# A change to a kernel

A Trainium2 kernel in raw Bass. Each change is traced through the code before it is run; then its result is given, and at the end why.

## The inputs

The reference program's inputs, by name, type and shape:

~~~text
x: float32 [1250, 512]
src: int32 [40000]
dst: int32 [40000]
edge_attr_32: float32 [40000, 32]
edge_attr_4: float32 [40000, 4]
L0_gnn_W_pre0: float32 [128, 128]
L0_gnn_b_pre0: float32 [128]
L0_gnn_W_pre1: float32 [128, 128]
L0_gnn_W_nd0: float32 [128, 128]
L0_gnn_b_nd0: float32 [128]
L0_gnn_W_nd1: float32 [128, 128]
L0_gnn_W_g1: float32 [256, 256]
L0_gnn_b_g1: float32 [256]
L0_gnn_W_g2: float32 [256, 256]
L0_gnn_b_g2: float32 [256]
L0_gnn_W_f1: float32 [32, 32]
L0_gnn_W_f2: float32 [32, 512]
L0_gnn_W_s1: float32 [384, 32]
L0_gnn_W_s2: float32 [32, 512]
L0_gnn_W_o0: float32 [128, 128]
L0_gnn_b_o0: float32 [128]
L0_gnn_W_o1: float32 [128, 128]
L0_ffn_router_w: float32 [8, 512]
L0_ffn_router_b: float32 [8]
L0_ffn_fc1_w: float32 [8, 2048, 512]
L0_ffn_fc1_b: float32 [8, 2048]
L0_ffn_fc2_w: float32 [8, 512, 1024]
L0_ffn_fc2_b: float32 [8, 512]
~~~

## The kernel

This version passes the check below. Parts that the changes do not touch are left out, as marked.

~~~python
from contextlib import ExitStack
import numpy as np
import concourse.bass as bass
from concourse import mybir
F32 = mybir.dt.float32
F32R = mybir.dt.float32r
I32 = mybir.dt.int32
ALU = mybir.AluOpType
ACT = mybir.ActivationFunctionType
N, D, E = 1250, 512, 40000
MUL = 128
G = 10
NG = N // G
EP = 125
EC = E // EP
STEP = 256
STEPS = (E - G) // STEP + G
REC = 38
A_LOC, B_ID, SH, ATTR = 0, 1, 2, 6
RECK = ATTR + 32
HID = 32
ROW = 3 * MUL + 4 * MUL
# ... lines 23 to 29 left out
def wait(eng, sem, value):
    if isinstance(value, int) and value <= 0:
        return
    eng.wait_ge(sem, value)
def prepare(nc, a, keep, scratch):
    with ExitStack() as ctx:
        def sb(name, shape, dt=F32):
            return ctx.enter_context(nc.sbuf_tensor(name, shape, dt))
        def ps(name, shape, dt=F32):
            return ctx.enter_context(nc.psum_tensor(name, shape, dt))
# ... lines 40 to 72 left out
        bpre0 = sb("bpre0", [128, 1])
        bg1 = sb("bg1", [128, 2])
        bg2 = sb("bg2", [128, 2])
# ... lines 76 to 81 stand in the diff
        n1s = sb("n1s", [128, 2, NG])
        n1T = sb("n1T", [128, NG])
        p0T = sb("p0T", [128, NG])
# ... lines 85 to 88 left out
        ps_prefix = ps("ps_prefix", [EP, 2, G])
        ps_xT = ps("ps_xT", [128, 4, NG])
        ps_p0 = ps("ps_p0", [128, NG])
        ps_pre = ps("ps_pre", [NG, 4, MUL])
# ... lines 93 to 98 left out
        w_in = sem("w_in")
        w4_in = sem("w4_in")
# ... lines 101 to 103 left out
        wide_consts = sem("wide_consts")
# ... lines 105 to 114 left out
        split_hi = sem("split_hi")
# ... lines 116 to 125 left out
        tab_hi = sem("tab_hi")
        tab_done = sem("tab_done")
# ... lines 128 to 140 left out
        def _(sp):
            sp.dma_start(a_int[:, :], a["src"].rearrange("(p c) -> p c", p=EP)).then_inc(ab_in, 16)
            sp.dma_start(b_int[:, :], a["dst"].rearrange("(p c) -> p c", p=EP)).then_inc(ab_in, 16)
            sp.dma_start(rec_all[:, :, :], a["rec"].rearrange("(p c) r -> p c r", p=EP)).then_inc(rec_in, 16)
            sp.dma_start(keep["x"][:, :, :], a["x"].rearrange("(g p) d -> p g d", p=NG)).then_inc(x_in, 16)
            sp.wait_ge(zeros_set, 1)
            fill = scratch["sorted"].rearrange("(k p f) r -> k p (f r)", k=FILLS, p=128)
            for i in range(FILLS):
                sp.dma_start(fill[i], zero_fill[:, :]).then_inc(filled, 16)
            sp.wait_ge(rec_done, 2)
            sp.wait_ge(pos_done, 1)
            def stage_pair(r):
                for i in range(2):
                    wait(sp, scattered[i], r * 16 * CH)
                    col = (2 * r + i) * CH
                    sp.dma_start(stage[i][:, :, :], rec_all[:, bass.ds(col, CH), :]).then_inc(staged[i], 16)
                    sp.dma_start(stage_pos[i][:, :], pos_i[:, bass.ds(col, CH)]).then_inc(staged[i], 16)
# ... lines 158 to 161 left out
        def _(pool):
            pool.memset(zero_fill[:, :], 0.0).then_inc(zeros_set, 1)
            pool.memset(keep["half"][:, :], 0.5).then_inc(zeros_set, 1)
            pool.memset(keep["ident"][:, :], 0.0).then_inc(wide_consts, 1)
            pool.memset(onesq[:, :], 1.0).then_inc(wide_consts, 1)
            pool.memset(zeros_e[:, :], 0.0).then_inc(wide_consts, 1)
# ... lines 168 to 178 stand in the diff
                               fill=0.0, base=-1, pattern=[[1, EP]], channel_multiplier=-1).then_inc(consts, 1)
            pool.wait_ge(filled, 16 * FILLS)
            def scatter_pair(r):
# ... lines 182 to 193 left out
        def _(dve):
            done = [0]
            def link(ins):
                done[0] += 1
                ins.then_inc(dve_step, 1)
                dve.wait_ge(dve_step, done[0])
            dve.wait_ge(ab_in, 32)
            link(dve.tensor_copy(a_f[:, :], a_int[:, :]))
            link(dve.tensor_scalar(grp[:, :], a_f[:, :], float(NG), None, ALU.is_ge))
            for g in range(2, G):
                link(dve.scalar_tensor_tensor(grp[:, :], a_f[:, :], float(NG * g), grp[:, :], ALU.is_ge, ALU.add))
            dve.wait_ge(rec_in, 16)
# ... lines 206 to 212 stand in the diff
                link(dve.tensor_tensor_scan(rank[:, g, :], mask[:, :], zeros_e[:, :], 0.0, ALU.add, ALU.add))
            dve.tensor_copy(small[:, 0, :], rank[:, :, EC - 1]).then_inc(totals, 1)
            dve.wait_ge(prefixed, 1)
            link(dve.tensor_scalar(cnt_i[:, 0, :], ps_prefix[:, 1, :], float(STEP - 1), None, ALU.add))
            link(dve.tensor_scalar(cnt_i[:, 1, :], cnt_i[:, 0, :], 8, 8, ALU.logical_shift_right, ALU.logical_shift_left))
            link(dve.tensor_copy(small[:, 1, :], cnt_i[:, 1, :]))
            link(dve.tensor_tensor_scan(small[:, 2, :], small[:, 1, :], zeros_e[:, 0:G], 0.0, ALU.add, ALU.add))
            link(dve.tensor_tensor(small[:, 3, :], small[:, 2, :], small[:, 1, :], ALU.subtract))
            link(dve.scalar_tensor_tensor(small[:, 4, :], small[:, 3, :], -1.0, ps_prefix[:, 0, :], ALU.add, ALU.add))
            for g in range(G):
                dve.scalar_tensor_tensor(rank[:, g, :], rank[:, g, :], small[:, 4, g:g + 1],
                                         zeros_e[:, :], ALU.add, ALU.add).then_inc(dve_step, 1)
                done[0] += 1
                link(dve.tensor_scalar(mask[:, :], grp[:, :], float(g), None, ALU.is_equal))
                if g == 0:
                    link(dve.tensor_tensor(pos[:, :], mask[:, :], rank[:, g, :], ALU.mult))
                else:
                    link(dve.tensor_tensor(picked[:, :], mask[:, :], rank[:, g, :], ALU.mult))
                    link(dve.tensor_tensor(pos[:, :], pos[:, :], picked[:, :], ALU.add))
            dve.tensor_copy(pos_i[:, :], pos[:, :]).then_inc(pos_done, 1)
            link(dve.tensor_scalar(step_f[:, :], step_no[:, :], small[0:1, 3, 1:2], None, ALU.is_ge))
            for g in range(2, G):
# ... lines 235 to 248 stand in the diff
            link(ins)
            for t in range(G):
# ... lines 251 to 253 left out
            link(dve.reciprocal(rstd[:, :], std[:, :]))
# ... lines 255 to 259 left out
            def tile(t):
                xn_t = keep["acc"][:, bass.ds(t, 1), :]
                wait(dve, xT_ps, t)
                dve.tensor_scalar(xs[:, 0:1, :], xn_t[:, :, 0:MUL], 1.0, None, ALU.mult).then_inc(xs_ready, 1)
                dve.tensor_scalar(xs[:, 1:4, :], xn_t[:, :, MUL:D].rearrange("p g (u m) -> p (g m) u", m=3),
                                  1.0, None, ALU.mult).then_inc(xs_ready, 1)
                dve.wait_ge(sq_ready, t + 1)
                dve.tensor_tensor(n1s[:, 0, :], sq[:, 0, :], sq[:, 1, :], ALU.add).then_inc(sq_sum, 1)
# ... lines 268 to 278 stand in the diff
                dve.wait_ge(nd_ps, t + 1)
                dve.tensor_scalar(keep["acc"][:, bass.ds(t, 1), :], ps_nd[:, :, :].rearrange("p a b -> p (a b)").unsqueeze(1),
                                  1.0, None, ALU.mult).then_inc(acc_ready, 1)
            tile(0)
            with dve.Fori(1, G) as t:
                tile(t)
        @block.scalar
        def _(act):
            for dst, src in ((wpre0[:, :], a["L0_gnn_W_pre0"]), (wpre1[:, :], a["L0_gnn_W_pre1"]),
# ... lines 288 to 291 left out
                             (bg1[:, :], a["bg1"]),
                             (bg2[:, :], a["bg2"]),
# ... lines 294 to 310 stand in the diff
                act.activation(xT[:, :, :], ps_xT[:, :, :], ACT.Copy).then_inc(xT_ready, 1)
                act.activation(sq[:, :, :], ps_xT[:, 1:4, :], ACT.Square).then_inc(sq_ready, 1)
                act.wait_ge(n1_sum, t + 1)
                act.activation(n1T[:, :], n1s[:, 1, :], ACT.Sqrt, scale=1.0 / 3.0).then_inc(n1_ready, 1)
# ... lines 315 to 319 left out
                act.wait_ge(tab_done, t + 1)
                wait(act, row_out, 16 * t)
                act.activation(brow[:, 0:3 * MUL], ps_pre[:, 0:3, :].rearrange("p a b -> p (a b)"), ACT.Copy).then_inc(row_pre, 1)
# ... lines 323 to 326 left out
                act.activation(brow[:, 3 * MUL:ROW], ps_nd[:, :, :].rearrange("p a b -> p (a b)"), ACT.Copy).then_inc(row_ready, 1)
                act.wait_ge(row_ready, t + 1)
                act.wait_ge(row_pre, t + 1)
                act.dma_start(scratch["rows"][bass.ds(t * NG, NG), :], brow[:, :]).then_inc(row_out, 16)
            tile(0)
            with act.Fori(1, G) as t:
# ... lines 333 to 335 left out
        def _(pe):
            pe.wait_ge(consts, 2)
# ... lines 338 to 344 stand in the diff
                wait(pe, sq_ready, t)
                for c in range(4):
                    ins = pe.transpose(ps_xT[:, c, :], xs[:, c, :], keep["ident"][0:NG, 0:NG])
# ... lines 348 to 351 left out
                wait(pe, tab_done, t)
# ... lines 353 to 379 left out
                ins.then_inc(nd_ps, 1)
            tile(0)
# ... lines 382 to 388 stand in the diff
        def ps(name, shape, dt=F32):
            return ctx.enter_context(nc.psum_tensor(name, shape, dt))
        def sem(name):
            return ctx.enter_context(nc.semaphore(name))
        rec = [sb(f"rec{k}", [128, 2, REC]) for k in range(U)]
        rows = [sb(f"rows{k}", [128, 2, ROW]) for k in range(U)]
        bidx = [sb(f"bidx{k}", [128, 2], I32) for k in range(U)]
        shs = [sb(f"shs{k}", [128, 2, 4]) for k in range(U)]
        sht = [sb(f"sht{k}", [128, 2, 3]) for k in range(U)]
        oh = [sb(f"oh{k}", [128, 2, NG]) for k in range(U)]
# ... lines 399 to 450 stand in the diff
                wait(pool, S["tile_summed"], 2 * (s - U + 1))
                pool.tensor_tensor(shs[k][:, :, :], rec[k][:, :, SH:SH + 4],
                                   one4[:, :].unsqueeze(1).to_broadcast([128, 2, 4]), ALU.mult).then_inc(S["sh_ready"], 1)
                pool.tensor_copy(bidx[k][:, :], rec[k][:, :, B_ID]).then_inc(S["bidx_ready"], 1)
                pool.wait_ge(S["bidx_ready"], s + 1)
# ... lines 456 to 507 stand in the diff
                    dve.wait_ge(S["a_ready"], 2 * s + t + 1)
                    wait(dve, S["ip_ps"], 2 * s + t - 1)
                    dve.tensor_tensor(prod[:, t, :], ps_a[t][:, :], rows[k][:, t, 0:3 * MUL],
# ... lines 511 to 520 stand in the diff
                dve.wait_ge(S["fs_ready"], 2 * n + 2)
                dve.wait_ge(S["s_ps"], n + 1)
                dve.tensor_tensor(w[:, t, :], ps_s[:, :], fs[:, t, :], ALU.mult).then_inc(S["w_ready"], 1)
                dve.wait_ge(S["x0s_ready"], n + 1)
                dve.scalar_tensor_tensor(dot[:, t, 1, :], x1[:, 1, :], sht[k][:, t, 1:2], dot[:, t, 0, :],
                                         ALU.mult, ALU.add).then_inc(S["dot1_ready"], 1)
                dve.wait_ge(S["w_ready"], n + 1)
                wv = w[:, t, :].rearrange("p (a b u) -> p a b u", a=2, b=2)[:, :, 0, :]
                dve.tensor_tensor(u[:, t, :, :], wv, x0.unsqueeze(1).to_broadcast([128, 2, MUL]),
                                  ALU.mult).then_inc(S["u_ready"], 1)
# ... lines 531 to 547 stand in the diff
                                  ).then_inc(S["feat_ready"], 1)
# ... lines 549 to 592 stand in the diff
                act.activation(soft[:, :], ps_hid[:, :], ACT.Abs).then_inc(S["abs_ready"], 1)
                act.wait_ge(S["abs_ready"], s + 1)
# ... lines 595 to 640 stand in the diff
                    ins = pe.transpose(ps_tr[0:RECK, t, :], rec[k][:, t, 0:RECK], keep["ident"][:, :])
# ... lines 642 to 710 stand in the diff
            return ctx.enter_context(nc.sbuf_tensor(name, shape, dt))
        def sem(name):
# ... lines 713 to 720 left out
def route(nc, a, keep, ctx, x3T, cw, cwT, fb2):
    def sb(name, shape, dt=F32):
        return ctx.enter_context(nc.sbuf_tensor(name, shape, dt))
    def ps(name, shape, dt=F32):
        return ctx.enter_context(nc.psum_tensor(name, shape, dt))
# ... lines 726 to 757 left out
    S = {n: sem(n) for n in names.split()}
    block = ctx.enter_context(nc.Block())
    @block.sync
    def _(sp):
        for dst, src in ((wo0[:, :], a["L0_gnn_W_o0"]), (wo1[:, :], a["L0_gnn_W_o1"]),
# ... lines 763 to 766 left out
            sp.dma_start(dst, src).then_inc(S["w2_in"], 16)
# ... lines 768 to 774 left out
    def _(dve):
        done = [0]
        def link(ins):
            done[0] += 1
            ins.then_inc(S["dve2_step"], 1)
            dve.wait_ge(S["dve2_step"], done[0])
        def linear(t):
# ... lines 782 to 786 left out
            dve.tensor_tensor(x_t[:, :, 0:MUL], ps_o[:, 0:1, :], x_t[:, :, 0:MUL], ALU.add).then_inc(S["x2_ready"], 1)
            x_v = x_t[:, :, MUL:D].rearrange("p g (u m) -> p (g m) u", m=3)
            dve.tensor_tensor(x_v, ps_o[:, 1:4, :], x_v, ALU.add).then_inc(S["x2_ready"], 1)
# ... lines 790 to 903 left out
def experts(nc, a, keep, x3T, cw, cwT, fb2, out):
    FC = FF // 128
    SUB = TOK // NG
    with ExitStack() as ctx:
        def sb(name, shape, dt=F32):
            return ctx.enter_context(nc.sbuf_tensor(name, shape, dt))
        def ps(name, shape, dt=F32):
            return ctx.enter_context(nc.psum_tensor(name, shape, dt))
# ... lines 912 to 914 left out
        w2 = [sb(f"w2_{i}", [128, FC, D]) for i in range(2)]
# ... lines 916 to 922 left out
        S = {n: sem(n) for n in names.split()}
# ... lines 924 to 927 left out
        def _(sp):
            def load(e, i):
                wait(sp, S["y_done"], (e - 1) * CHUNKS * SUB)
                sp.dma_start(w1[i][:, :, :], a["w1t"][bass.ds(e, 1)].rearrange("e (c p) f -> p (e c) f", p=128)).then_inc(w1_in[i], 16)
                sp.dma_start(b1[i][:, :], a["b1"][bass.ds(e, 1)].rearrange("e p f -> p (e f)")).then_inc(w1_in[i], 16)
                sp.dma_start(w2[i][:, :, :], a["w2t"][bass.ds(e, 1)].rearrange("e (c p) d -> p (e c) d", p=128)).then_inc(w2_in[i], 16)
# ... lines 934 to 952 left out
        def _(act):
            def body(e, i, r, c, g):
                for f in range(FC):
                    act.wait_ge(S["h_ps"], g * FC + f + 1)
                    wait(act, S["a_ready"], g * FC + f - 1)
                    if f == 0:
                        act.wait_ge(w1_in[i], 32 * r + 32)
                    act.activation(gate[:, f % 2, :], ps_h[f % 4][:, 0, :], ACT.Silu, bias=b1[i][:, f:f + 1]
                                   ).then_inc(S["gate_ready"], 1)
            loop(act, body)
        @block.vector
        def _(dve):
# ... lines 965 to 968 left out
            def body(e, i, r, c, g):
                for f in range(FC):
                    dve.wait_ge(S["gate_ready"], g * FC + f + 1)
                    wait(dve, S["y_ps"], g * SUB)
                    dve.scalar_tensor_tensor(act_a[:, f, :], ps_h[f % 4][:, 1, :], b1[i][:, FC + f:FC + f + 1],
                                             gate[:, f % 2, :], ALU.add, ALU.mult).then_inc(S["a_ready"], 1)
                for t in range(SUB):
                    dve.wait_ge(S["y_ps"], g * SUB + t + 1)
                    if t == 0:
                        wait(dve, S["y_done"], g * SUB)
                        dve.wait_ge(S["bias_done"], G)
                    x_t = keep["x"][:, bass.ds(c * SUB + t, 1), :].rearrange("p a d -> p (a d)")
                    dve.scalar_tensor_tensor(x_t, ps_y[t][:, :], cw[:, bass.ds(c * SUB + t, 1), bass.ds(e, 1)].rearrange("p a b -> p (a b)"),
                                             x_t, ALU.mult, ALU.add).then_inc(S["y_done"], 1)
            loop(dve, body)
        @block.tensor
        def _(pe):
# ... lines 986 to 990 left out
            def body(e, i, r, c, g):
                pe.wait_ge(w1_in[i], 32 * r + 32)
                for f in range(FC):
                    wait(pe, S["a_ready"], g * FC + f - 3)
                    for h in range(2):
                        for k in range(4):
                            col = h * FF + f * 128
                            ins = pe.matmul(ps_h[f % 4][:, h, :].unsqueeze(1), w1[i][:, k, col:col + 128],
                                            x3T[:, k:k + 1, bass.ds(c * TOK, TOK)], start=(k == 0), stop=(k == 3))
                    ins.then_inc(S["h_ps"], 1)
                pe.wait_ge(w2_in[i], 16 * r + 16)
                pe.wait_ge(S["a_ready"], g * FC + FC)
                for t in range(SUB):
                    wait(pe, S["y_done"], g * SUB + t - 1)
                    for f in range(FC):
                        ins = pe.matmul(ps_y[t][:, :], act_a[:, f, t * NG:(t + 1) * NG], w2[i][:, f, :],
                                        start=(f == 0), stop=(f == FC - 1))
                    ins.then_inc(S["y_ps"], 1)
# ... lines 1009 to 1013 left out
def program(nc, a, out):
    with ExitStack() as ctx:
        keep = {}
        def sb(name, shape, dt=F32):
            keep[name] = ctx.enter_context(nc.sbuf_tensor(name, shape, dt))
        scratch = {"sorted": nc.dram_tensor("sorted_recs", (STEPS * STEP, REC), F32, kind="Internal").ap(),
                   "rows": nc.dram_tensor("node_rows", (N, ROW), F32, kind="Internal").ap()}
        sb("x", [NG, G, D])
        sb("acc", [NG, G, D])
        sb("ident", [128, 128])
        sb("half", [128, 1])
        with ExitStack() as gnn:
# ... lines 1026 to 1038 stand in the diff
        ffn(nc, a, keep, scratch, out)
def kernel(**inputs):
    import concourse.bacc as _bacc
    from concourse.bass_utils import run_bass_kernel_spmd as _run
    i = {k: np.ascontiguousarray(v) for k, v in inputs.items()}
    rec = np.zeros((E, REC), np.float32)
    rec[:, SH:SH + 4] = i["edge_attr_4"]
# ... lines 1046 to 1062 left out
~~~

## The check

Each version is built for the chip and then run in the instruction-level simulator with its race detector on. The run must end, and the outputs must be finite and agree with the reference within bounds. A version can fail by a data race, a semaphore race, a deadlock, NaN or inf, wrong values, a read of memory that it has not written, or a refusal by the build. The simulator fills memory that was never written with NaN and refuses most reads of bytes that still belong to an earlier tile. The race detector takes semaphore waits and drains, with what follows from them, as order. Queue order serves between TensorE's matmuls and transposes, except in the row-tile case below; on another engine it does not order a compute instruction's write after an earlier compute instruction's read, whatever the distance. It also counts as data races, when nothing orders them, two engines on one PSUM bank and 32-partition quadrant, reads included; two matmuls from different row tiles of one tiling mode into one bank and quadrant; and two Pool instructions in which different Q7 cores both read or both write the same 16 partitions, the cores being counted from each operand's start partition. A wait on an engine's compute instruction covers its earlier compute instructions. Most reads of SBUF or PSUM bytes last written under another tensor's name are refused, padding included.

## Change 1, to the kernel above

~~~diff
--- before.py
+++ after.py
@@ -76,6 +76,7 @@
         bnd0 = sb("bnd0", [1, MUL])
         ones_row = sb("ones_row", [1, NG])
         ws1ab = sb("ws1ab", [128, 2, 4, HID])
+        w2_raw = sb("w2_raw", [128, 4 * MUL])
         xs = sb("xs", [NG, 4, MUL])
         xT = sb("xT", [128, 4, NG])
         sq = sb("sq", [128, 3, NG])
@@ -168,11 +169,13 @@
             pool.memset(ones_row[:, :], 1.0).then_inc(wide_consts, 1)
             pool.memset(eps_t[:, :], EPS).then_inc(wide_consts, 1)
             pool.memset(keep["wf1"][:, :, :], 0.0).then_inc(wide_consts, 1)
+            pool.memset(keep["ws1c"][:, :, :], 0.0).then_inc(wide_consts, 1)
+            pool.memset(ws1ab[:, :, :, :], 0.0).then_inc(wide_consts, 1)
             pool.iota(keep["iota"][:, :], [[1, NG]], base=0, channel_multiplier=0,
                       allow_small_or_imprecise_dtypes=True).then_inc(wide_consts, 1)
             pool.iota(step_no[:, :], [[STEP, STEPS]], base=0, channel_multiplier=0,
                       allow_small_or_imprecise_dtypes=True).then_inc(wide_consts, 1)
-            pool.wait_ge(wide_consts, 8)
+            pool.wait_ge(wide_consts, 10)
             pool.affine_select(out=keep["ident"][:, :], in_=keep["ident"][:, :], compare_op=ALU.not_equal,
                                fill=1.0, base=0, pattern=[[-1, 128]], channel_multiplier=1).then_inc(consts, 1)
             pool.affine_select(out=tri[:, :], in_=onesq[:, :], compare_op=ALU.is_ge,
@@ -206,7 +209,7 @@
             dve.scalar_tensor_tensor(rec_all[:, :, A_LOC], grp[:, :], float(-NG), a_f[:, :],
                                      ALU.mult, ALU.add).then_inc(rec_done, 1)
             dve.tensor_copy(rec_all[:, :, B_ID], b_int[:, :]).then_inc(rec_done, 1)
-            dve.wait_ge(wide_consts, 8)
+            dve.wait_ge(wide_consts, 10)
             dve.wait_ge(rec_done, 2)
             for g in range(G):
                 link(dve.tensor_scalar(mask[:, :], grp[:, :], float(g), None, ALU.is_equal))
@@ -235,14 +238,10 @@
                 link(dve.scalar_tensor_tensor(step_f[:, :], step_no[:, :], small[0:1, 3, g:g + 1], step_f[:, :],
                                               ALU.is_ge, ALU.add))
             link(dve.tensor_copy(keep["step_group"][:, :], step_f[:, :]))
-            dve.wait_ge(w4_in, 16 * 8)
-            for w in ("wf2", "ws2"):
-                dve.tensor_copy(keep[w][:, :], keep[w + "_raw"][:, :]).then_inc(split_hi, 1)
-            dve.wait_ge(split_hi, 2)
-            for w in ("wf2", "ws2"):
-                for q in (32, 96):
-                    link(dve.tensor_tensor(keep[w][q:q + 32, :], keep[w + "_raw"][q:q + 32, :],
-                                           keep[w][q:q + 32, :].bitcast(F32), ALU.subtract))
+            dve.wait_ge(w4_in, 16 * 4)
+            dve.tensor_copy(keep["w2"][:, 0, :], w2_raw[:, :]).then_inc(split_hi, 1)
+            dve.wait_ge(split_hi, 1)
+            link(dve.tensor_tensor(keep["w2"][:, 1, :], w2_raw[:, :], keep["w2"][:, 0, :].bitcast(F32), ALU.subtract))
             dve.wait_ge(x_in, 16)
             for t in range(G):
                 ins = dve.bn_stats(stats[:, t, :], keep["x"][:, t, :])
@@ -268,11 +267,11 @@
                 dve.wait_ge(sq_sum, t + 1)
                 dve.tensor_tensor(n1s[:, 1, :], n1s[:, 0, :], sq[:, 2, :], ALU.add).then_inc(n1_sum, 1)
                 dve.wait_ge(pre_ps, t + 1)
-                dve.tensor_scalar(keep["tab_hi"][:, bass.ds(t, 1), :], ps_pre[:, :, :].rearrange("p a b -> p (a b)").unsqueeze(1),
-                                  1.0, None, ALU.mult).then_inc(tab_hi, 1)
+                pre = ps_pre[:, :, :].rearrange("p a b -> p (a b)").unsqueeze(1)
+                tab_t = keep["tab"][:, bass.ds(t, 1), :, :]
+                dve.tensor_scalar(tab_t[:, :, 0, :], pre, 1.0, None, ALU.mult).then_inc(tab_hi, 1)
                 dve.wait_ge(tab_hi, t + 1)
-                dve.tensor_tensor(keep["tab_lo"][:, bass.ds(t, 1), :], ps_pre[:, :, :].rearrange("p a b -> p (a b)").unsqueeze(1),
-                                  keep["tab_hi"][:, bass.ds(t, 1), :].bitcast(F32), ALU.subtract).then_inc(tab_done, 1)
+                dve.tensor_tensor(tab_t[:, :, 1, :], pre, tab_t[:, :, 0, :].bitcast(F32), ALU.subtract).then_inc(tab_done, 1)
                 dve.wait_ge(g_ready, 2 * t + 2)
                 dve.tensor_tensor(xgT[:, :, :], xT[:, 1:4, :], gT[:, 1:2, :].to_broadcast([128, 3, NG]),
                                   ALU.mult).then_inc(xg_ready, 1)
@@ -294,17 +293,17 @@
                              (bnd0[:, :], a["L0_gnn_b_nd0"].rearrange("(c p) -> c p", c=1))):
                 act.dma_start(dst, src).then_inc(w_in, 16)
             w_s1 = a["L0_gnn_W_s1"].rearrange("(c p) k -> c p k", p=MUL)
-            act.wait_ge(wide_consts, 8)
-            for q in range(4):
+            act.wait_ge(wide_consts, 10)
+            for q in range(2):
                 for c in range(2):
-                    act.dma_start(ws1ab[:, c, q, :], w_s1[c]).then_inc(w_in, 16)
-                act.dma_start(keep["ws1c"][:, q, :], w_s1[2]).then_inc(w_in, 16)
+                    act.dma_start(ws1ab[:, c, 2 + q, :], w_s1[c]).then_inc(w_in, 16)
+                act.dma_start(keep["ws1c"][:, 2 + q, :], w_s1[2]).then_inc(w_in, 16)
                 act.dma_start(keep["wf1"][ATTR:RECK, q, :], a["L0_gnn_W_f1"]).then_inc(w_in, 16)
-                act.dma_start(keep["wf2_raw"][32 * q:32 * q + 32, :], a["wf2"]).then_inc(w4_in, 16)
-                act.dma_start(keep["ws2_raw"][32 * q:32 * q + 32, :], a["ws2"]).then_inc(w4_in, 16)
+                act.dma_start(w2_raw[32 * q:32 * q + 32, :], a["wf2"]).then_inc(w4_in, 16)
+                act.dma_start(w2_raw[64 + 32 * q:96 + 32 * q, :], a["ws2"]).then_inc(w4_in, 16)
             act.wait_ge(var_done, 1)
             act.activation(std[:, :], mv[:, :, 1], ACT.Sqrt, bias=eps_t[:, :]).then_inc(std_done, 1)
-            act.wait_ge(w_in, 16 * 26)
+            act.wait_ge(w_in, 16 * 18)
             def tile(t):
                 act.wait_ge(xT_ps, t + 1)
                 wait(act, nd_ps, t)
@@ -338,7 +337,7 @@
             pe.wait_ge(totals, 1)
             pe.matmul(ps_prefix[:, 0, :], tri[:, :], small[:, 0, :], start=True, stop=True)
             pe.matmul(ps_prefix[:, 1, :], onesq[:, :], small[:, 0, :], start=True, stop=True).then_inc(prefixed, 1)
-            pe.wait_ge(w_in, 16 * 26)
+            pe.wait_ge(w_in, 16 * 18)
             def tile(t):
                 pe.wait_ge(xs_ready, 2 * t + 2)
                 wait(pe, xT_ready, t)
@@ -382,7 +381,8 @@
             with pe.Fori(1, G) as t:
                 tile(t)
 def edges(nc, keep, scratch):
-    U = 3
+    U = 4
+    ROUNDS = (STEPS - 3) // U
     with ExitStack() as ctx:
         def sb(name, shape, dt=F32):
             return ctx.enter_context(nc.sbuf_tensor(name, shape, dt))
@@ -399,52 +399,66 @@
         q0s = [sb(f"q0s{k}", [NG, 2, MUL], F32R) for k in range(U)]
         recT = [sb(f"recT{k}", [RECK, 2, 128]) for k in range(U)]
         ohT = [sb(f"ohT{k}", [NG, 2, 128], F32R) for k in range(U)]
+        z = [sb(f"z{k}", [128, 2, 128], F32R) for k in range(U)]
         prod = sb("prod", [128, 2, 3 * MUL])
-        ipT = sb("ipT", [128, 2, 128])
-        soft = sb("soft", [128, 512])
-        ssp = sb("ssp", [128, 512])
-        z = [sb(f"z{k}", [128, 4, 128], F32R) for k in range(U)]
+        ipT = sb("ipT", [128, 3, 2, 128])
+        soft = sb("soft", [128, 256])
+        ssp = sb("ssp", [128, 256])
+        zc = sb("zc", [128, 256], F32R)
         fs = sb("fs", [128, 2, 4 * MUL])
         w = sb("w", [128, 2, 4 * MUL])
         u = sb("u", [128, 2, 2, MUL])
         dot = sb("dot", [128, 2, 3, MUL])
         v3 = sb("v3", [128, 2, 3, MUL])
         feat = sb("feat", [128, 2, 4 * MUL])
+        sqrt3 = sb("inv_sqrt3", [128, 3])
+        one4 = sb("one4", [128, 4])
+        is_lo = sb("is_lo", [128, 1])
+        sign = sb("sign", [128, 1])
         ps_tr = ps("ps_tr", [128, 4, 128])
         ps_a = [ps(f"ps_a{t}", [128, 3 * MUL]) for t in range(2)]
-        ps_ip = ps("ps_ip", [128, 2, 128])
-        ps_hid = ps("ps_hid", [128, 512])
+        ps_ip = ps("ps_ip", [128, 3, 128])
+        ps_hid = ps("ps_hid", [128, 256])
         ps_f = ps("ps_f", [128, 4 * MUL])
         ps_s = ps("ps_s", [128, 4 * MUL])
         ps_sum = ps("ps_sum", [NG, 4 * MUL])
         rec_landed = [sem(f"rec_landed{k}") for k in range(U)]
         rows_landed = [[sem(f"rows_landed{k}_{t}") for t in range(2)] for k in range(U)]
-        names = ("const_set bidx_ready sh_ready oh_ready q0_ready v3_ready z_lo tr_done recT_ready ohT_ready a_ready prod_ready "
-                 "ip_ps ip_ready hid_f hid_done abs_ready exp_ready ln_ready ssp_ready z_hi f_ps fs_ready s_ps "
-                 "w_ready u_ready x0s_ready dot1_ready dot2_ready w4_ready out1_done feat_ready tile_summed acc_done")
+        names = ("const_set bidx_ready sh_ready oh_ready q0_ready v3_ready z_ready tr_done recT_ready ohT_ready "
+                 "a_ready prod_ready ip_ps ip_ready hid_done abs_ready exp_ready ln_ready ssp_ready zc_ready f_ps "
+                 "fs_ready s_ps w_ready u_ready x0s_ready dot1_ready dot2_ready w4_ready out1_done feat_ready "
+                 "tile_summed acc_done")
         S = {n: sem(n) for n in names.split()}
         block = ctx.enter_context(nc.Block())
-        sqrt3 = sb("inv_sqrt3", [128, 3])
-        one4 = sb("one4", [128, 4])
+        def has(s):
+            return not isinstance(s, int) or 0 <= s < STEPS
+        def steps(eng, body):
+            for s in range(U):
+                body(s, s, 0)
+            with eng.Fori(1, ROUNDS) as r:
+                for k in range(U):
+                    body(r * U + k, k, r)
+            for s in range(ROUNDS * U, STEPS):
+                body(s, s % U, s // U)
+        def ahead(k, rnd, n):
+            return (k + n) % U, rnd + (k + n) // U
         @block.sync
         def _(sp):
-            def load(s, k):
+            def load(s, k, rnd):
                 wait(sp, S["tr_done"], s - U + 1)
                 sp.dma_start(rec[k][:, :, :],
                              scratch["sorted"][bass.ds(s * STEP, STEP), :].rearrange("(t p) r -> p t r", p=128)
                              ).then_inc(rec_landed[k], 16)
-            for k in range(U):
-                load(k, k)
-            assert STEPS % U == 1
-            with sp.Fori(1, STEPS // U) as r:
-                for k in range(U):
-                    load(r * U + k, k)
-            load(STEPS - 1, 0)
+            steps(sp, load)
         @block.gpsimd
         def _(pool):
             pool.memset(sqrt3[:, :], 3.0 ** -0.5).then_inc(S["const_set"], 1)
             pool.memset(one4[:, :], 1.0).then_inc(S["const_set"], 1)
-            pool.wait_ge(S["const_set"], 2)
+            for q in range(4):
+                lo = q % 2 == 0
+                pool.memset(is_lo[32 * q:32 * q + 32, :], 1.0 if lo else 0.0).then_inc(S["const_set"], 1)
+                pool.memset(sign[32 * q:32 * q + 32, :], -1.0 if lo else 1.0).then_inc(S["const_set"], 1)
+            pool.wait_ge(S["const_set"], 10)
             def first(s, k, rnd):
                 pool.wait_ge(rec_landed[k], 16 * (rnd + 1))
                 wait(pool, S["feat_ready"], 2 * (s - U + 1))
@@ -456,52 +470,30 @@
                 pool.tensor_tensor(sht[k][:, :, :], rec[k][:, :, SH + 1:SH + 4],
                                    sqrt3[:, :].unsqueeze(1).to_broadcast([128, 2, 3]), ALU.mult).then_inc(S["sh_ready"], 1)
                 for t in range(2):
-                    pool.tensor_scalar(oh[k][:, t, :], keep["iota"][:, :], rec[k][:, t, A_LOC:A_LOC + 1], None,
-                                       ALU.is_equal).then_inc(S["oh_ready"], 1)
                     pool.indirect_dma_start(
                         out=rows[k][:, t, :], out_offset=None, in_=scratch["rows"],
                         in_offset=bass.IndirectOffsetOnAxis(ap=bidx[k][:, t:t + 1], axis=0)
                     ).then_inc(rows_landed[k][t], 16)
-                g = pool.value_load(keep["step_group"][0:1, bass.ds(s, 1)], min_val=0, max_val=G - 1)
-                for i, tab in enumerate(("tab_hi", "tab_lo")):
-                    pool.tensor_copy(q0s[k][:, i:i + 1, :], keep[tab][:, bass.ds(g, 1), 3 * MUL:4 * MUL]
-                                     ).then_inc(S["q0_ready"], 1)
+                for t in range(2):
+                    pool.tensor_scalar(oh[k][:, t, :], keep["iota"][:, :], rec[k][:, t, A_LOC:A_LOC + 1], None,
+                                       ALU.is_equal).then_inc(S["oh_ready"], 1)
             def vectors(s, k, t):
                 pool.wait_ge(S["w_ready"], 2 * s + t + 1)
                 wait(pool, S["feat_ready"], 2 * s + t - 1)
                 pool.tensor_tensor(v3[:, t, :, :], rows[k][:, t, 4 * MUL:ROW].rearrange("p (m u) -> p m u", m=3),
                                    w[:, t, MUL:2 * MUL].unsqueeze(1).to_broadcast([128, 3, MUL]),
                                    ALU.mult).then_inc(S["v3_ready"], 1)
-            def low(s, k):
-                pool.wait_ge(S["z_hi"], s + 1)
-                pool.tensor_tensor(z[k][0:64, :, :].rearrange("p a b -> p (a b)"), ssp[0:64, :],
-                                   z[k][0:64, :, :].bitcast(F32).rearrange("p a b -> p (a b)"),
-                                   ALU.subtract).then_inc(S["z_lo"], 1)
-            first(0, 0, 0)
-            first(1, 1, 0)
-            low(0, 0)
-            for k in range(U):
-                first(k + 2, (k + 2) % U, (k + 2) // U)
-                vectors(k, k, 0)
-                low(k + 1, (k + 1) % U)
-                vectors(k, k, 1)
-            with pool.Fori(1, STEPS // U - 1) as r:
-                for k in range(U):
-                    s = r * U + k
-                    first(s + 2, (k + 2) % U, r + (k + 2) // U)
-                    vectors(s, k, 0)
-                    low(s + 1, (k + 1) % U)
-                    vectors(s, k, 1)
-            for s in range(STEPS - 1 - U, STEPS):
-                if s + 2 < STEPS:
-                    first(s + 2, (s + 2) % U, (s + 2) // U)
-                vectors(s, s % U, 0)
-                if s + 1 < STEPS:
-                    low(s + 1, (s + 1) % U)
-                vectors(s, s % U, 1)
+            def body(s, k, rnd):
+                vectors(s, k, 0)
+                if has(s + 3):
+                    first(s + 3, *ahead(k, rnd, 3))
+                vectors(s, k, 1)
+            for s in range(3):
+                first(s, s, 0)
+            steps(pool, body)
         @block.vector
         def _(dve):
-            dve.wait_ge(S["const_set"], 2)
+            dve.wait_ge(S["const_set"], 10)
             def products(s, k, rnd):
                 for t in range(2):
                     dve.wait_ge(rows_landed[k][t], 16 * (rnd + 1))
@@ -511,10 +503,15 @@
                                       ALU.mult).then_inc(S["prod_ready"], 1)
             def softplus(s):
                 dve.wait_ge(S["ln_ready"], s + 1)
-                wait(dve, S["z_lo"], s)
+                wait(dve, S["z_ready"], s)
                 dve.scalar_tensor_tensor(ssp[:, :], ps_hid[:, :], 0.0, soft[:, :], ALU.max, ALU.add
                                          ).then_inc(S["ssp_ready"], 1)
-            def message(s, k, t):
+            def split(s, k):
+                dve.wait_ge(S["zc_ready"], s + 1)
+                wait(dve, S["s_ps"], 2 * (s - U + 1))
+                dve.scalar_tensor_tensor(z[k][:, :, :].rearrange("p a b -> p (a b)"), ssp[:, :], is_lo[:, :],
+                                         zc[:, :].bitcast(F32), ALU.mult, ALU.add).then_inc(S["z_ready"], 1)
+            def head(s, k, t):
                 n = 2 * s + t
                 x0 = rows[k][:, t, 3 * MUL:4 * MUL]
                 x1 = rows[k][:, t, 4 * MUL:ROW].rearrange("p (m u) -> p m u", m=3)
@@ -531,17 +528,17 @@
                 dve.wait_ge(S["dot1_ready"], n + 1)
                 dve.scalar_tensor_tensor(dot[:, t, 2, :], x1[:, 2, :], sht[k][:, t, 2:3], dot[:, t, 1, :],
                                          ALU.mult, ALU.add).then_inc(S["dot2_ready"], 1)
+            def tail(s, k, t):
+                n = 2 * s + t
                 wait(dve, S["tile_summed"], n - 1)
+                dve.wait_ge(S["dot2_ready"], n + 1)
+                dve.tensor_tensor(dot[:, t, 0, :], dot[:, t, 2, :], w[:, t, 3 * MUL:4 * MUL],
+                                  ALU.mult).then_inc(S["w4_ready"], 1)
                 dve.wait_ge(S["v3_ready"], n + 1)
-                dve.wait_ge(S["u_ready"], n + 1)
                 for m in range(3):
                     dve.scalar_tensor_tensor(feat[:, t, (1 + m) * MUL:(2 + m) * MUL], u[:, t, 1, :],
                                              shs[k][:, t, 1 + m:2 + m], v3[:, t, m, :], ALU.mult, ALU.add
                                              ).then_inc(S["out1_done"], 1)
-                    if m == 0:
-                        dve.wait_ge(S["dot2_ready"], n + 1)
-                        dve.tensor_tensor(dot[:, t, 0, :], dot[:, t, 2, :], w[:, t, 3 * MUL:4 * MUL],
-                                          ALU.mult).then_inc(S["w4_ready"], 1)
                 dve.wait_ge(S["w4_ready"], n + 1)
                 dve.wait_ge(S["out1_done"], 3 * n + 3)
                 dve.tensor_tensor(feat[:, t, 0:MUL], u[:, t, 0, :], dot[:, t, 0, :], ALU.add
@@ -549,44 +546,44 @@
             def total(s):
                 g = dve.value_load(keep["step_group"][0:1, bass.ds(s, 1)], min_val=0, max_val=G - 1)
                 dve.wait_ge(S["tile_summed"], 2 * s + 2)
+                wait(dve, S["acc_done"], s)
                 dve.tensor_tensor(keep["acc"][:, bass.ds(g, 1), :], ps_sum[:, :].unsqueeze(1),
                                   keep["acc"][:, bass.ds(g, 1), :], ALU.add).then_inc(S["acc_done"], 1)
-            def before():
-                products(0, 0, 0)
-                softplus(0)
-            def last():
-                dve.wait_ge(S["acc_done"], STEPS - 2)
-                total(STEPS - 2)
-                message(STEPS - 1, 0, 0)
-                message(STEPS - 1, 0, 1)
-                dve.wait_ge(S["acc_done"], STEPS - 1)
-                total(STEPS - 1)
-            def both(s, k, rnd):
-                products(s + 1, (k + 1) % U, rnd)
-                if not (isinstance(s, int) and s == 0):
-                    wait(dve, S["acc_done"], s - 1)
+            def body(s, k, rnd):
+                if has(s + 1):
+                    products(s + 1, *ahead(k, rnd, 1))
+                head(s, k, 0)
+                if has(s - 1):
                     total(s - 1)
-                message(s, k, 0)
-                softplus(s + 1)
-                message(s, k, 1)
-            before()
-            for k in range(U):
-                both(k, k, (k + 1) // U)
-            with dve.Fori(1, STEPS // U) as r:
-                for k in range(U):
-                    both(r * U + k, k, r + (k + 1) // U)
-            last()
+                tail(s, k, 0)
+                if has(s + 1):
+                    softplus(s + 1)
+                head(s, k, 1)
+                if has(s + 1):
+                    split(s + 1, ahead(k, rnd, 1)[0])
+                tail(s, k, 1)
+            products(0, 0, 0)
+            softplus(0)
+            split(0, 0)
+            steps(dve, body)
+            total(STEPS - 1)
         @block.scalar
         def _(act):
+            act.preload_act_table_set("natural_log_exp_and_others")
+            act.wait_ge(S["const_set"], 10)
             def transposed(s, k):
+                g = act.value_load(keep["step_group"][0:1, bass.ds(s, 1)], min_val=0, max_val=G - 1)
                 act.wait_ge(S["tr_done"], s + 1)
                 wait(act, S["hid_done"], s - U + 1)
                 act.activation(recT[k][:, :, :], ps_tr[0:RECK, 0:2, :], ACT.Copy).then_inc(S["recT_ready"], 1)
                 act.activation(ohT[k][:, :, :], ps_tr[0:NG, 2:4, :], ACT.Copy).then_inc(S["ohT_ready"], 1)
-            def inner(s):
-                act.wait_ge(S["ip_ps"], 2 * s + 2)
+                act.activation(q0s[k][:, :, :].unsqueeze(1),
+                               keep["tab"][:, bass.ds(g, 1), :, 3 * MUL:4 * MUL].bitcast(F32), ACT.Copy
+                               ).then_inc(S["q0_ready"], 1)
+            def inner(s, t):
+                act.wait_ge(S["ip_ps"], 2 * s + t + 1)
                 wait(act, S["hid_done"], s)
-                act.activation(ipT[:, :, :], ps_ip[:, :, :], ACT.Copy, scale=1.0 / 3.0).then_inc(S["ip_ready"], 1)
+                act.activation(ipT[:, :, t, :], ps_ip[:, :, :], ACT.Copy, scale=1.0 / 3.0).then_inc(S["ip_ready"], 1)
             def softplus(s):
                 act.wait_ge(S["hid_done"], s + 1)
                 wait(act, S["ssp_ready"], s)
@@ -595,46 +592,46 @@
                 act.activation(soft[:, :], soft[:, :], ACT.Exp, scale=-1.0).then_inc(S["exp_ready"], 1)
                 act.wait_ge(S["exp_ready"], s + 1)
                 act.activation(soft[:, :], soft[:, :], ACT.Ln, bias=keep["half"][:, :], scale=0.5).then_inc(S["ln_ready"], 1)
-            def high(s, k):
+            def rounded(s):
                 act.wait_ge(S["ssp_ready"], s + 1)
-                wait(act, S["s_ps"], 2 * (s - U + 1))
-                act.activation(z[k][:, :, :], ssp[:, :].rearrange("p (a b) -> p a b", a=4), ACT.Copy).then_inc(S["z_hi"], 1)
-            def filters(s, k, t, rnd):
+                wait(act, S["z_ready"], s)
+                act.activation(zc[:, :], ssp[:, :], ACT.Copy, scale=sign[:, :]).then_inc(S["zc_ready"], 1)
+            def filters(s, k, rnd, t):
                 n = 2 * s + t
                 act.wait_ge(S["sh_ready"], 2 * s + 2)
                 wait(act, S["feat_ready"], n - 1)
-                act.wait_ge(rows_landed[k][t], 16 * (rnd + 1))
-                act.activation(dot[:, t, 0, :], rows[k][:, t, 4 * MUL:5 * MUL], ACT.Copy,
-                               scale=sht[k][:, t, 0:1]).then_inc(S["x0s_ready"], 1)
                 act.wait_ge(S["f_ps"], n + 1)
                 act.activation(fs[:, t, 0:2 * MUL], ps_f[:, 0:2 * MUL], ACT.Copy,
                                scale=shs[k][:, t, 0:1]).then_inc(S["fs_ready"], 1)
                 act.activation(fs[:, t, 2 * MUL:4 * MUL], ps_f[:, 2 * MUL:4 * MUL], ACT.Copy).then_inc(S["fs_ready"], 1)
-            def both(s, k, nxt, rnd):
-                transposed(s + 1, nxt)
-                filters(s, k, 0, rnd)
-                inner(s + 1)
-                softplus(s + 1)
-                filters(s, k, 1, rnd)
-                high(s + 1, nxt)
+                act.wait_ge(rows_landed[k][t], 16 * (rnd + 1))
+                act.activation(dot[:, t, 0, :], rows[k][:, t, 4 * MUL:5 * MUL], ACT.Copy,
+                               scale=sht[k][:, t, 0:1]).then_inc(S["x0s_ready"], 1)
+            def body(s, k, rnd):
+                filters(s, k, rnd, 0)
+                if has(s + 1):
+                    inner(s + 1, 0)
+                    inner(s + 1, 1)
+                if has(s + 2):
+                    transposed(s + 2, ahead(k, rnd, 2)[0])
+                if has(s + 1):
+                    softplus(s + 1)
+                filters(s, k, rnd, 1)
+                if has(s + 1):
+                    rounded(s + 1)
             transposed(0, 0)
-            inner(0)
+            inner(0, 0)
+            inner(0, 1)
+            transposed(1, 1)
             softplus(0)
-            high(0, 0)
-            for k in range(U):
-                both(k, k, (k + 1) % U, 0)
-            with act.Fori(1, STEPS // U) as r:
-                for k in range(U):
-                    both(r * U + k, k, (k + 1) % U, r)
-            filters(STEPS - 1, 0, 0, STEPS // U)
-            filters(STEPS - 1, 0, 1, STEPS // U)
+            rounded(0)
+            steps(act, body)
         @block.tensor
         def _(pe):
             def transposes(s, k, rnd):
                 pe.wait_ge(rec_landed[k], 16 * (rnd + 1))
                 pe.wait_ge(S["oh_ready"], 2 * s + 2)
                 wait(pe, S["ohT_ready"], s)
-                wait(pe, S["recT_ready"], s)
                 for t in range(2):
                     pe.transpose(ps_tr[0:NG, 2 + t, :], oh[k][:, t, :], keep["ident"][:, :])
                 for t in range(2):
@@ -642,69 +639,75 @@
                 ins.then_inc(S["tr_done"], 1)
             def gathers(s, k):
                 g = pe.value_load(keep["step_group"][0:1, bass.ds(s, 1)], min_val=0, max_val=G - 1)
-                pe.wait_ge(S["recT_ready"], s + 1)
-                wait(pe, S["ssp_ready"], s)
-                pe.matmul(ps_hid[:, 0:256], keep["wf1"][:, :, :].rearrange("p q k -> p (q k)"),
-                          recT[k][:, :, :].rearrange("p a b -> p (a b)"), start=True, stop=True)
                 pe.wait_ge(S["ohT_ready"], s + 1)
                 for t in range(2):
                     wait(pe, S["prod_ready"], 2 * s + t - 1)
-                    for i, tab in enumerate(("tab_hi", "tab_lo")):
-                        ins = pe.matmul(ps_a[t][:, :].unsqueeze(1), ohT[k][:, t, :],
-                                        keep[tab][:, bass.ds(g, 1), 0:3 * MUL], start=(i == 0), stop=(i == 1))
+                    for i in range(2):
+                        ins = pe.matmul(ps_a[t][:, :].unsqueeze(1).unsqueeze(1), ohT[k][:, t, :],
+                                        keep["tab"][:, bass.ds(g, 1), i:i + 1, 0:3 * MUL], start=(i == 0), stop=(i == 1))
                     ins.then_inc(S["a_ready"], 1)
-            def inner(s, k):
-                for t in range(2):
-                    pe.wait_ge(S["prod_ready"], 2 * s + t + 1)
-                    if t == 0:
-                        wait(pe, S["ip_ready"], s)
-                    for m in range(3):
-                        ins = pe.matmul(ps_ip[:, t, :], prod[:, t, m * MUL:(m + 1) * MUL], keep["ident"][:, :],
-                                        start=(m == 0), stop=(m == 2))
-                    ins.then_inc(S["ip_ps"], 1)
+            def inner(s, t):
+                pe.wait_ge(S["prod_ready"], 2 * s + t + 1)
+                wait(pe, S["ip_ready"], 2 * s + t)
+                for m in range(3):
+                    ins = pe.transpose(ps_ip[:, m, :], prod[:, t, m * MUL:(m + 1) * MUL], keep["ident"][:, :])
+                ins.then_inc(S["ip_ps"], 1)
             def hidden(s, k):
-                pe.wait_ge(S["q0_ready"], 2 * s + 2)
+                pe.wait_ge(S["recT_ready"], s + 1)
+                wait(pe, S["ssp_ready"], s)
+                pe.matmul(ps_hid[:, :], keep["wf1"][:, :, :].rearrange("p q k -> p (q k)"),
+                          recT[k][:, :, :].rearrange("p a b -> p (a b)"), start=True, stop=False)
+                pe.wait_ge(S["q0_ready"], s + 1)
                 for i in range(2):
-                    pe.matmul(ps_hid[:, 256:512], q0s[k][:, i, :], ohT[k][:, :, :].rearrange("p a b -> p (a b)"),
-                              start=(i == 0), stop=False)
-                pe.wait_ge(S["ip_ready"], s + 1)
-                pe.matmul(ps_hid[:, 256:512], keep["ws1c"][:, :, :].rearrange("p q k -> p (q k)"),
-                          ipT[:, :, :].rearrange("p a b -> p (a b)"), start=False, stop=True).then_inc(S["hid_done"], 1)
+                    pe.matmul(ps_hid[:, :], q0s[k][:, i, :], ohT[k][:, :, :].rearrange("p a b -> p (a b)"),
+                              start=False, stop=False)
+                pe.wait_ge(S["ip_ready"], 2 * s + 2)
+                for m in range(3):
+                    ins = pe.matmul(ps_hid[:, :], keep["ws1c"][:, :, :].rearrange("p q k -> p (q k)"),
+                                    ipT[:, m, :, :].rearrange("p a b -> p (a b)"), start=False, stop=(m == 2))
+                ins.then_inc(S["hid_done"], 1)
             def weights(s, k, t):
                 n = 2 * s + t
-                pe.wait_ge(S["z_lo"], s + 1)
+                pe.wait_ge(S["z_ready"], s + 1)
                 wait(pe, S["fs_ready"], 2 * n)
-                pe.matmul(ps_f[:, :], z[k][:, t, :], keep["wf2"][:, :], start=True, stop=True).then_inc(S["f_ps"], 1)
                 wait(pe, S["w_ready"], n)
-                pe.matmul(ps_s[:, :], z[k][:, 2 + t, :], keep["ws2"][:, :], start=True, stop=True).then_inc(S["s_ps"], 1)
+                for i in range(2):
+                    f = pe.matmul(ps_f[:, :], z[k][0:64, t, :], keep["w2"][0:64, i, :], start=(i == 0), stop=(i == 1))
+                    if i == 1:
+                        f.then_inc(S["f_ps"], 1)
+                    g = pe.matmul(ps_s[:, :], z[k][64:128, t, :], keep["w2"][64:128, i, :], start=(i == 0), stop=(i == 1))
+                g.then_inc(S["s_ps"], 1)
             def sums(s, k, t):
                 if t == 0:
                     wait(pe, S["acc_done"], s)
                 pe.wait_ge(S["feat_ready"], 2 * s + t + 1)
                 pe.matmul(ps_sum[:, :], oh[k][:, t, :], feat[:, t, :], start=(t == 0), stop=(t == 1)
                           ).then_inc(S["tile_summed"], 1)
-            def both(s, k, nxt, rnd):
-                transposes(s + 1, nxt, rnd)
-                gathers(s + 1, nxt)
+            def body(s, k, rnd):
                 weights(s, k, 0)
-                inner(s + 1, nxt)
-                hidden(s + 1, nxt)
+                if has(s + 1):
+                    inner(s + 1, 0)
+                if has(s - 1):
+                    sums(s - 1, (k - 1) % U, 1)
+                if has(s + 1):
+                    inner(s + 1, 1)
+                if has(s + 2):
+                    transposes(s + 2, *ahead(k, rnd, 2))
+                if has(s + 1):
+                    hidden(s + 1, ahead(k, rnd, 1)[0])
                 weights(s, k, 1)
+                if has(s + 2):
+                    gathers(s + 2, ahead(k, rnd, 2)[0])
                 sums(s, k, 0)
-                sums(s, k, 1)
             transposes(0, 0, 0)
             gathers(0, 0)
             inner(0, 0)
+            inner(0, 1)
+            transposes(1, 1, 0)
             hidden(0, 0)
-            for k in range(U):
-                both(k, k, (k + 1) % U, (k + 1) // U)
-            with pe.Fori(1, STEPS // U) as r:
-                for k in range(U):
-                    both(r * U + k, k, (k + 1) % U, r + (k + 1) // U)
-            weights(STEPS - 1, 0, 0)
-            weights(STEPS - 1, 0, 1)
-            sums(STEPS - 1, 0, 0)
-            sums(STEPS - 1, 0, 1)
+            gathers(1, 1)
+            steps(pe, body)
+            sums(STEPS - 1, (STEPS - 1) % U, 1)
 def ffn(nc, a, keep, scratch, out):
     with ExitStack() as ctx:
         def sb(name, shape, dt=F32):
@@ -1026,13 +1029,10 @@
             ctx_, ctx = ctx, gnn
             sb("iota", [128, NG])
             sb("step_group", [1, STEPS], I32)
-            sb("tab_hi", [NG, G, 4 * MUL], F32R)
-            sb("tab_lo", [NG, G, 4 * MUL], F32R)
+            sb("tab", [NG, G, 2, 4 * MUL], F32R)
             sb("wf1", [RECK, 4, HID])
             sb("ws1c", [128, 4, HID])
-            for n in ("wf2", "ws2"):
-                sb(n, [128, 4 * MUL], F32R)
-                sb(n + "_raw", [128, 4 * MUL])
+            sb("w2", [128, 2, 4 * MUL], F32R)
             prepare(nc, a, keep, scratch)
             edges(nc, keep, scratch)
             ctx = ctx_
~~~

### Trace

1. Hunks in order.
- `w2_raw` [128, 512] is new. Pool zeroes `ws1c` and `ws1ab`; `wide_consts` waits go 8 to 10 on Pool, DVE and ACT.
- DVE splits `w2_raw` into `w2[:, 0]` and `w2[:, 1]`; `w4_in` wait 64, `split_hi` wait 1.
- `tab_hi` and `tab_lo` merge into `tab`.
- ACT loads `wf1` slots 0,1 and `ws1ab`/`ws1c` slots 2,3; `w_in` wait 16*18 on ACT and PE.
- `edges`: U = 4, `ROUNDS`, new shapes for `z`, `ipT`, `ps_ip`, `ps_hid`; new `zc`, `is_lo`, `sign`; helper `steps`.
- Pool: eight quadrant memsets, `const_set` 10; `low` and the `q0s` copy leave; `oh` follows the gathers.
- DVE: `split`, `head`, `tail`; the `u_ready` wait goes.
- ACT: table preload, `q0s` copy, `inner(s, t)`, `rounded`.
- PE: `inner` by transposes, one `ps_hid` group, `weights` on two row tiles; the `recT_ready` wait leaves `transposes`.
- `program`: `tab`, `w2`.

2. Counts in `prepare`. `wide_consts`: ident, onesq, zeros_e, ones_row, eps_t, wf1 and two iotas were 8; two memsets make 10. ACT waits 10 before its DMAs into the zeroed weights. `w_in`: 26 was 10 + 4*4, now 10 + 2*4 = 18. `w4_in`: 2*2 DMAs = 64, covering partitions 0-31, 32-63, 64-95, 96-127 of `w2_raw`. All agree.

3. Loop bounds. STEPS = 39990 // 256 + 10 = 166, ROUNDS = 163 // 4 = 40. Static s = 0..3, loop s = 4..159, static s = 160..165. Inside the loop `has` is always true and the largest index is 159 + 3 = 162, below 166. At s = 162 Pool runs `first(165)` with `ahead(2, 40, 3)` = (1, 41), and 165 = 41*4 + 1.

4. PSUM. `ps_tr` 2048 B, two `ps_a` 1536 B, `ps_ip` 1536 B, `ps_hid` 1024 B, and `ps_f`, `ps_s`, `ps_sum` 2048 B each: eight tensors, each within one bank's size. The two row tiles of `weights` write `ps_f` and `ps_s`, separate tensors, each always from the same row tile.

5. The new Pool memsets. In queue order, with no wait between them:
`pool.memset(sqrt3[:, :], ...)`, `pool.memset(one4[:, :], 1.0)`, then for q = 0..3 `pool.memset(is_lo[32 * q:32 * q + 32, :], ...)` and the same on `sign`. The first wait is `pool.wait_ge(S["const_set"], 10)`, after all ten.
Cores counted from each operand's start partition: `one4` starts at 0, so core 2 writes partitions 32-47 and core 3 writes 48-63. For q = 0, cores 0 and 1 write 0-31, the same cores as in `one4`. For q = 1, `is_lo[32:64]` starts at 32, so core 0 writes 32-47 and core 1 writes 48-63. For q = 2, core 0 writes 64-79, which core 4 writes in `one4`. For q = 3, core 0 writes 96-111 against core 6.
Does anything order `one4` against `is_lo[32:64]`? The old `wait_ge(const_set, 2)` directly after `one4` is replaced by the wait for 10 further down. The Trainium skill, "GPSIMD Engine Reference", states that consecutive Pool instructions are no barrier between cores: each core starts its next instruction when its own share ends. The check counts two Pool instructions in which different cores both write the same 16 partitions as a race, and words the rule by partitions, not bytes. The pair meets that wording, though the tensors differ. The old `low` used `[0:64]`, starting at 0, so an offset start on Pool in `edges` is new. This is a data race at the head of `edges`.

6. Does the pipeline progress? Prologue: `first(0..2)` gives `oh_ready` 6. PE `transposes(0)`, ACT `transposed(0)`, PE `gathers(0)`, DVE `products(0)`. PE `inner(0, 1)` needs `ip_ready` 1 from ACT `inner(0, 0)`; `hidden(0)` needs `ip_ready` 2 and `q0_ready` 1; `gathers(1)` needs `ohT_ready` 2, which ACT gives before `softplus(0)`. At s = 1 Pool's `first(4)` waits `feat_ready` 2 and `tile_summed` 2; `sums(0, 1)` sits behind `weights(1, 0)` and `inner(2, 0)`, which need `z_ready` 2 and rows of step 2, none depending on `first(4)`. `tail(1, 0)` needs `v3_ready` 3, issued before `first(4)`. `total(0)` needs `tile_summed` 2, and `sums(1, 0)` needs `acc_done` 1 after it. At s = 80 `first(83)` waits 160, given by `sums(79, 1)` in the same pattern. At the end `sums(165, 1)` makes 332 = 2*165 + 2 for `total(165)`. No cycle.

7. Removed waits. `u_ready`: `tail` waits `dot2_ready` n + 1 before reading `u`, and that DVE instruction follows the write of `u`, so the wait covers it. `recT_ready` in `transposes`: `ohT_ready` s comes from the ACT instruction after the `recT` copy. `rec[k]` reload waits `tr_done` s - 3; those transposes waited `oh_ready`, now Pool's last readers of `rec[k]`.

8. New buffers. `q0s[k]`, `recT[k]`, `ohT[k]` are rewritten after `hid_done` s - 3, and `gathers(s - 4)` precedes `hidden(s - 4)` on PE. `ps_ip` is rewritten after `ip_ready` 2s + t, the copy of the previous tile. `prod[t]` waits `ip_ps` 2s + t - 1, which is `inner(s - 1, t)`. `ipT` waits `hid_done` s. `zc` waits `z_ready` s; `ssp` waits `z_ready` s, which follows `zc_ready` s. `z[k]` waits `s_ps` 2(s - 3), the last matmul of `weights(s - 4, 1)`. `w` and `u` in `head` follow `fs_ready`, which follows `feat_ready` n - 1. ACT and DVE wait `const_set` 10 before `sign` and `is_lo`. Each is closed by the line named.

9. Values. `ps_hid` partitions 0-63 take `wf1` slots 0,1; partitions 64-127 take `ws1ab` and `ws1c` slots 2,3; the other slots are zero. The group has `start=True` only on its first matmul. On q = 0, 2, z = ssp - round(ssp); on q = 1, 3, z = round(ssp). Against `w2` high plus low this gives the full product. Three `ws1c` matmuls add the transposed parts, each scaled 1/3 as before. The lines that build `ps_pre[:, 3]` are left out.

10. Legality. The inputs of `split` all start at partition 0 in SBUF. `ACT.Copy` takes a [128, 1] scale, a pointer operand that the Trainium skill, "ScalarE: Activation LUTs", allows. On float32r matmuls with 64-row tiles and on `preload_act_table_set` the Trainium skill does not say.

11. Weighing. Counts, loop bounds, progress, buffer reuse and, `ps_pre[:, 3]` apart, values close on printed lines. The one open fault is step 5: full-width memsets and quadrant memsets on Pool with no wait between, present on every schedule and met at the first instructions of `edges`. A pass would need the detector to apply that rule only to shared bytes; a build refusal of step 10's operands would come earlier but has no support in the printed lines. The forecast is a data race among the Pool memsets.

Verdict before the run: it fails with a data race (chance of passing: 24 in 100).

### Result

The version failed with a data race.

~~~text
RaceCondition: Serialization hazard (Pool instruction with Q7 core 2 writing SBUF partitions 32-47 then Pool instruction with Q7 core 0 writing SBUF partitions 32-47): the earlier instruction is Pool instruction #341 and engine Pool is only synchronized with Pool instructions through #339 when the current instruction issues; two Q7 cores both reading, or both writing, the same 16 SBUF partitions at the same time can corrupt data and hang the Pool engine (seen on trn2 hardware). Make the Pool engine wait for the earlier instruction's completion before it issues the current one.
Earlier instruction:
I-743 :  PL Memset out=[dt.float32@one4_set:[[4, 128], [1, 4]]] mode=Const constant=1065353216  update:S[const_set]++1
Current instruction:
I-746 :  PL Memset out=[dt.float32@is_lo_set+32:[[1, 32], [1, 1]]] mode=Const constant=0  update:S[const_set]++1
~~~

## Trying a fix

Step 5 found this: #341 is the `one4` memset, whose core 2 writes partitions 32-47; I-746 is `is_lo[32:64]`, whose core 0 writes them. Pool is synchronized only through #339. The wait for 2, which the change removed after `one4`, has to return before the quadrant memsets.

~~~diff
--- before.py
+++ after.py
@@ -455,4 +455,5 @@
             pool.memset(sqrt3[:, :], 3.0 ** -0.5).then_inc(S["const_set"], 1)
             pool.memset(one4[:, :], 1.0).then_inc(S["const_set"], 1)
+            pool.wait_ge(S["const_set"], 2)
             for q in range(4):
                 lo = q % 2 == 0
~~~

The wait covers both full-width memsets. The eight quadrant memsets use cores 0 and 1 on a different 32 partitions for each `q`, so none conflicts with another, and the wait for 10 guards what follows. Their increments come after the new wait, so the count stays sound. The main risk is a fault hidden until now in the steps, such as the accumulation in `ps_hid` from 38, 125 and 128 rows or the 64-row tiles; the printed waits speak against one. Chance of passing: 77 in 100.

The patched version passed the check.

The run confirms the cause: with `pool.wait_ge(S["const_set"], 2)` after `one4` the check passes, though the patched version was not run on a chip. The patch cures the fault, since Pool now waits for both full-width memsets. It gives up only their possible overlap with the quadrant memsets of `q = 0`, at the head of `edges`. A wait for 4 between the memsets of `q = 0` and `q = 1` would also order the pair.

## Why change 1 failed

The rule comes from the message and the check: two Q7 cores must not both write, or both read, the same 16 partitions unsynchronized, even where the tensors share no bytes.

The original kernel also issued `sqrt3` and `one4` back to back, but both start at partition 0, so each partition keeps one core.

The message reports corruption and hangs seen on trn2; this kernel was not run on a chip.

The trace in hindsight. Step 5 decided it and holds. Its core numbering came from the check.

The result settles step 11's doubt: the rule applies by partitions, without shared bytes. Step 10's doubts are settled for the build and the simulator, since the patched version keeps the 64-row float32r matmuls and the table preload. Step 9 rested on left-out lines for `ps_pre[:, 3]`; the patched version's values bear it out. No second fault was reported.

To carry over. When a change adds a Pool compute instruction, moves its operand's start partition or removes a wait, count the Q7 cores from each operand's start. Compare the instruction with every other Pool instruction, before or after it, that no wait or drain orders against it: different cores both writing, or both reading, the same 16 partitions are reported as a race even across different tensors.
